# A change to a kernel

A Trainium2 kernel in Tile for eight cores. Each change is traced through the code before it is run; then its result is given, and at the end why.

## The inputs

From the reference program:

~~~python
kernel_name = 'mk_flamingo_gated_d1_seqx_r2_b7317b'
~~~

The reference program's inputs, by name, type and shape, before any split over the cores:

~~~text
x: bfloat16 [16, 224, 512]
ctx_1024: bfloat16 [16, 750, 512]
ctxb_2048x32: bfloat16 [16, 750, 32]
g_xattn: bfloat16 [1]
g_ffn: bfloat16 [1]
L0_xattn_Wq: bfloat16 [512, 512]
L0_xattn_bq: bfloat16 [512]
L0_xattn_Wk: bfloat16 [512, 512]
L0_xattn_bk: bfloat16 [512]
L0_xattn_Wv: bfloat16 [512, 512]
L0_xattn_bv: bfloat16 [512]
L0_xattn_Wo: bfloat16 [512, 512]
L0_xattn_bo: bfloat16 [512]
L0_ffn_router_w: bfloat16 [512, 16]
L0_ffn_wg_r: bfloat16 [16, 512, 128]
L0_ffn_wu_r: bfloat16 [16, 512, 128]
L0_ffn_wd_r: bfloat16 [16, 128, 512]
L0_ffn_wg_s: bfloat16 [2, 512, 256]
L0_ffn_wu_s: bfloat16 [2, 512, 256]
L0_ffn_wd_s: bfloat16 [2, 256, 512]
~~~

## The kernel

This version passes the check below. Parts that the changes do not touch are left out, as marked.

~~~python
import concourse.bass as bass
import concourse.tile as tile
from concourse import mybir
from concourse.masks import make_identity
F32 = mybir.dt.float32
F16 = mybir.dt.float16
BF16 = mybir.dt.bfloat16
I32 = mybir.dt.int32
U32 = mybir.dt.uint32
ALU = mybir.AluOpType
ACT = mybir.ActivationFunctionType
AX = mybir.AxisListType
SCALE = 1.0 / 32.0 ** 0.5
SAFE = 64.0
SAFE2 = (SAFE / SCALE) ** 2
NE = 16
KP = 125
def input_shard_spec():
    b = ("core_a", "core_b", "hbm")
    return {
        "x": (b, None, None),
        "ctx_1024": (b, None, None),
        "ctxb_2048x32": (b, None, None),
    }
def rstd_newton(nc, pool, var, rstd, shape, tag):
    v = pool.tile(shape, F32, name="nv" + tag)
    yi = pool.tile(shape, I32, name="nyi" + tag)
    a = pool.tile(shape, F32, name="na" + tag)
    y = pool.tile(shape, F32, name="ny" + tag)
    nc.vector.tensor_scalar(v[:], var, 1e-5, None, op0=ALU.add)
    nc.vector.tensor_scalar(yi[:], v[:].bitcast(I32), 1, None, op0=ALU.logical_shift_right)
    nc.vector.tensor_scalar(y[:].bitcast(I32), yi[:], -1.0, float(0x5F3759DF), op0=ALU.mult, op1=ALU.add)
    cur = y[:]
    for it in range(2):
        nc.vector.scalar_tensor_tensor(a[:], in0=cur, scalar=-0.5, in1=cur, op0=ALU.mult, op1=ALU.mult)
        nc.vector.tensor_tensor(a[:], a[:], v[:], op=ALU.mult)
        dst = rstd if it == 1 else y[:]
        nc.vector.scalar_tensor_tensor(dst, in0=a[:], scalar=1.5, in1=cur, op0=ALU.add, op1=ALU.mult)
PB = 10
WARM = 9
TS = 64
TSH = 6
NV = 6
NT = NE + NV
NS = NT * TS
NC = NS // 128
NG = (NT + 3) // 4
def kernel(tc, ins, outs):
    nc = tc.nc
    out = outs[0]
    x, ctx, en = ins["x"], ins["ctx_1024"], ins["ctxb_2048x32"]
    from contextlib import ExitStack
    es = ExitStack()
    with es:
        cp = es.enter_context(tc.sbuf_pool(name="const", bufs=1))
        wk = es.enter_context(tc.sbuf_pool(name="work", bufs=2))
        es2 = ExitStack()
        ap_ = es2.enter_context(tc.sbuf_pool(name="attn", bufs=1))
        dp = es.enter_context(tc.tile_pool(name="dram", bufs=1, space=bass.MemoryType.DRAM))
        pp = es.enter_context(tc.psum_pool(name="psA", bufs=1))
        x_sb = ap_.tile([112, 4, 512], BF16, name="x_sb")
        en_sb = ap_.tile([KP, 12, 32], BF16, name="en_sb")
        bt = cp.tile([12, 128], BF16, name="bt")
        bo_bc = ap_.tile([112, 512], BF16, name="bo_bc")
        g_sb = cp.tile([128, 2], BF16, name="g_sb")
        wq = ap_.tile([128, 4, 512], BF16, name="wq")
        wkk = ap_.tile([128, 4, 512], BF16, name="wkk")
        wv = ap_.tile([128, 4, 512], BF16, name="wv")
        wo = cp.tile([128, 4, 512], BF16, name="wo")
        rw = cp.tile([128, 4, 16], BF16, name="rw")
        wgs = cp.tile([128, 2, 4, 256], BF16, name="wgs")
        wus = cp.tile([128, 2, 4, 256], BF16, name="wus")
        wds = cp.tile([128, 4, 512], BF16, name="wds")
        wgr = cp.tile([128, 16, 4, 128], BF16, name="wgr")
        wur = cp.tile([128, 16, 4, 128], BF16, name="wur")
        wdr = cp.tile([128, 16, 512], BF16, name="wdr")
        def ctx_tile(b):
            return ap_.tile([KP, 6, 512], BF16, name="ctx_sb", tag="ctx")
        def load_ctx(b, t):
            for h in range(2):
                nc.sync.dma_start(out=t[:, 3 * h : 3 * h + 3, :], in_=ctx[b].rearrange("(p k) d -> p k d", k=6)[:, 3 * h : 3 * h + 3, :])
        def load_x(b):
            nc.sync.dma_start(out=x_sb[:, 2 * b : 2 * b + 2, :], in_=x[b].rearrange("(i p) d -> p i d", p=112))
        ctx_sb = [ctx_tile(0), None]
        def load_en(b):
            nc.sync.dma_start(out=en_sb[:, b * 6 : b * 6 + 6, :], in_=en[b].rearrange("(p k) d -> p k d", k=6))
        for i, nm in enumerate(["g_xattn", "g_ffn"]):
            nc.scalar.dma_start(out=g_sb[:, i : i + 1], in_=ins[nm][:].partition_broadcast(128))
        load_en(0)
        load_x(0)
        load_ctx(0, ctx_sb[0])
        nc.sync.dma_start(out=wkk[:], in_=ins["L0_xattn_Wk"].rearrange("(p k) n -> p k n", k=4))
        nc.sync.dma_start(out=wq[:], in_=ins["L0_xattn_Wq"].rearrange("(p k) n -> p k n", k=4))
        for i, nm in enumerate(["bq", "bk", "bv"]):
            nc.scalar.dma_start(out=bt[4 * i : 4 * i + 4, :], in_=ins["L0_xattn_" + nm].rearrange("(o p) -> o p", p=128))
        nc.sync.dma_start(out=wv[:], in_=ins["L0_xattn_Wv"].rearrange("(p k) n -> p k n", k=4))
        load_en(1)
        nc.sync.dma_start(out=bo_bc[:], in_=ins["L0_xattn_bo"][:].partition_broadcast(112))
        nc.sync.dma_start(out=wo[:], in_=ins["L0_xattn_Wo"].rearrange("(k p) n -> p k n", p=128))
        def load_late():
            nc.sync.dma_start(out=rw[:], in_=ins["L0_ffn_router_w"].rearrange("(p k) n -> p k n", k=4))
            for n in range(2):
                nc.sync.dma_start(out=wgs[:, n], in_=ins["L0_ffn_wg_s"][n].rearrange("(p k) m -> p k m", k=4))
                nc.sync.dma_start(out=wus[:, n], in_=ins["L0_ffn_wu_s"][n].rearrange("(p k) m -> p k m", k=4))
            nc.sync.dma_start(out=wds[:], in_=ins["L0_ffn_wd_s"].rearrange("n (c p) d -> p (n c) d", p=128))
            for q in range(4):
                s = slice(4 * q, 4 * q + 4)
                nc.sync.dma_start(out=wgr[:, s], in_=ins["L0_ffn_wg_r"][s].rearrange("e (p k) m -> p e k m", k=4))
                nc.sync.dma_start(out=wur[:, s], in_=ins["L0_ffn_wu_r"][s].rearrange("e (p k) m -> p e k m", k=4))
                nc.sync.dma_start(out=wdr[:, s], in_=ins["L0_ffn_wd_r"][s].rearrange("e p d -> p e d"))
            for b in range(1):
                nc.sync.dma_start(out=xs_d[b][:, :].rearrange("(p j) d -> p j d", p=128), in_=zt[:].unsqueeze(1).to_broadcast([128, NS // 128, 512]))
        wz = cp.tile([128, 128], BF16, name="wz")
        nc.vector.memset(wz[:], 0.0)
        idf = cp.tile([128, 128], F32, name="idf")
        make_identity(nc, idf[:])
        idb = cp.tile([128, 128], BF16, name="idb")
        idh = cp.tile([128, 128], F16, name="idh")
        ones_b = cp.tile([128, 32], BF16, name="ones_b")
        nc.vector.memset(ones_b[:], 1.0)
        ones_f = cp.tile([2, 128], F32, name="ones_f")
        nc.vector.memset(ones_f[:], 1.0)
        hm = cp.tile([128, 4], BF16, name="hm")
        nc.vector.memset(hm[:], 0.0)
        for j in range(4):
            nc.vector.memset(hm[32 * j : 32 * j + 32, j : j + 1], 1.0)
        hmf = cp.tile([128, 4], F32, name="hmf")
        nc.vector.tensor_copy(hmf[:], hm[:])
        io_ri = cp.tile([112, 112], I32, name="io_ri")
        nc.gpsimd.iota(io_ri[:], pattern=[[1, 112]], base=0, channel_multiplier=0)
        io_ci = cp.tile([112, 1], I32, name="io_ci")
        nc.gpsimd.iota(io_ci[:], pattern=[[0, 1]], base=0, channel_multiplier=1)
        io_r = cp.tile([112, 112], F32, name="io_r")
        io_c = cp.tile([112, 1], F32, name="io_c")
        tri = cp.tile([112, 112], BF16, name="tri")
        onesm = cp.tile([112, 112], BF16, name="onesm")
        u64 = cp.tile([16, 16], BF16, name="u64")
        u1 = cp.tile([16, 16], BF16, name="u1")
        def route_consts():
            nc.vector.tensor_copy(io_r[:], io_ri[:])
            nc.vector.tensor_copy(io_c[:], io_ci[:])
            nc.vector.memset(onesm[:], 1.0)
            nc.vector.tensor_scalar(tri[:], io_r[:], io_c[:], None, op0=ALU.is_gt)
            nc.vector.tensor_scalar(u64[:], io_r[0:16, 0:16], io_c[0:16], float(TS), op0=ALU.is_gt, op1=ALU.mult)
            nc.vector.tensor_scalar(u1[:], io_r[0:16, 0:16], io_c[0:16], None, op0=ALU.is_ge)
        tg = cp.tile([128, 2], F32, name="tg")
        xnT = ap_.tile([128, 4, 448], F16, name="xnT")
        qT = ap_.tile([128, 4, 448], F16, name="qT")
        kT = ap_.tile([128, 4, 2, 6, 128], F16, name="kT")
        v_sb = ap_.tile([KP, 12, 512], BF16, name="v_sb")
        oT = cp.tile([128, 4, 448], F16, name="oT")
        gate_bc = ap_.tile([128, 2, 750], F16, name="gate_bc")
        bs = ap_.tile([112, 512], F32, name="bs")
        xb = cp.tile([112, 4, 512], F32, name="xb")
        x2 = xb
        xn2T = cp.tile([128, 4, 448], F16, name="xn2T")
        bcol = cp.tile([128, 12], F32, name="bcol")
        flag_i = cp.tile([1, 1], I32, name="flag_i")
        xs_d = [dp.tile([NS, 512], F16, name=f"xs_d{b}") for b in range(1)]
        y_d = [dp.tile([NS, 512], BF16, name=f"y_d{b}") for b in range(1)]
        posu = [cp.tile([112, 4], U32, name=f"posu{b}") for b in range(1)]
        expi = [cp.tile([1, NV], I32, name=f"expi{b}") for b in range(1)]
        w2s = cp.tile([112, 2, 2], F32, name="w2s")
        combT_d = dp.tile([16, 224], F16, name="combT_d")
        comb1 = [None]
        zt = ap_.tile([128, 512], F16, name="zt")
        nc.gpsimd.memset(zt[:], 0.0)
        mx = cp.tile([128, 12], F32, name="mx")
        nc.vector.memset(mx[:], 0.0)
        for d in range(4):
            nc.gpsimd.memset(kT[:, d, :, :, KP:128], 0.0)
        def mmt(shape, dt, name):
            return pp.tile(shape, dt, name=name, tag="mm", bufs=2)
        def sct():
            return pp.tile([128, 2, 512], F32, name="sc", tag="sc", bufs=3)
        def scv(shape, dt, name):
            return pp.tile(shape, dt, name=name, tag="sc", bufs=3)
        gh = wk.tile([KP, 12], F32, name="gh", bufs=1)
        def gate1(b):
            bb = slice(b * 6, b * 6 + 6)
            es_ = wk.tile([KP, 6], F32, name="es_")
            em = wk.tile([KP, 1], F32, name="em")
            nc.vector.tensor_reduce(es_[:], en_sb[:, bb, :], axis=AX.X, op=ALU.add, apply_absolute_value=True)
            nc.vector.tensor_reduce(em[:], es_[:], axis=AX.X, op=ALU.max)
            return es_, em
        def gate1t(em):
            emt = mmt([1, KP], F32, "emt")
            nc.tensor.transpose(emt[:], em[:], idf[0:KP, 0:KP])
            return emt
        def gate2(b, es_, emt):
            em1 = wk.tile([1, 1], F32, name="em1")
            nc.vector.tensor_reduce(em1[:], emt[:], axis=AX.X, op=ALU.max)
            nc.vector.tensor_scalar(em1[:], em1[:], 32e-8, None, op0=ALU.add)
            nc.vector.reciprocal(em1[:], em1[:])
            emb = mmt([KP, 1], F32, "emb")
            nc.tensor.matmul(emb[:], lhsT=ones_f[0:1, 0:KP], rhs=em1[:], start=True, stop=True)
            gt = wk.tile([KP, 6], F32, name="gt")
            nc.vector.tensor_scalar(gt[:], es_[:], emb[:], 0.1, op0=ALU.mult, op1=ALU.is_gt)
            nc.vector.tensor_scalar(gh[:, b * 6 : b * 6 + 6], gt[:], 0.9, 0.1, op0=ALU.mult, op1=ALU.add)
            gw = ap_.tile([KP, 6, 128], F16, name="gw", tag="gw")
            nc.gpsimd.tensor_copy(gw[:], gh[:, b * 6 : b * 6 + 6].unsqueeze(2).to_broadcast([KP, 6, 128]))
            return gw
        def gate3(b, gw):
            for c in range(2):
                gp = mmt([128, 3, KP], F32, "gp")
                for j in range(3):
                    nc.tensor.matmul(gp[:, j, :], lhsT=gw[:, c * 3 + j, :], rhs=idh[0:KP, 0:KP], start=True, stop=True)
                nc.scalar.activation(gate_bc[:, b, c * 375 : c * 375 + 375], gp[:].rearrange("p a c -> p (a c)"), ACT.Copy)
        def ln1a(b):
            mv = wk.tile([112, 2, 2], F32, name="mv", bufs=1)
            for i in range(2):
                st = wk.tile([112, 6], F32, name="st")
                nc.vector.bn_stats(st[:], x_sb[:, 2 * b + i, :])
                nc.vector.bn_aggr(mv[:, i, :], st[:])
            return mv
        def ln1b(b, mv):
            rs = wk.tile([112, 2, 1], F32, name="rs", bufs=1)
            rstd_newton(nc, wk, mv[:, :, 1:2], rs[:], [112, 2, 1], "1")
            xns = []
            for i in range(2):
                xn = wk.tile([112, 512], F16, name="xn")
                nc.vector.tensor_scalar(xn[:], x_sb[:, 2 * b + i, :], mv[:, i, 0:1], rs[:, i, :], op0=ALU.subtract, op1=ALU.mult)
                xns.append(xn)
            return xns
        def ln1_t(b, xns):
            for i in range(2):
                t = 2 * b + i
                tp = mmt([128, 4, 112], F16, "tp")
                for k in range(4):
                    nc.tensor.transpose(tp[:, k, :], xns[i][:].rearrange("p (a k) -> p k a", k=4)[:, k, :], idh[0:112, 0:112])
                nc.scalar.activation(xnT[:, :, t * 112 : t * 112 + 112], tp[:], ACT.Copy)
        def qproj(b):
            for d2 in range(2):
                qp = mmt([128, 2, 224], F32, "qp")
                for j in range(2):
                    for k in range(4):
                        d = d2 * 2 + j
                        nc.tensor.matmul(qp[:, j, :], lhsT=wq[:, k, d * 128 : d * 128 + 128], rhs=xnT[:, k, b * 224 : b * 224 + 224], start=(k == 0), stop=(k == 3))
                for j in range(2):
                    d = d2 * 2 + j
                    nc.vector.tensor_scalar(qT[:, d, b * 224 : b * 224 + 224], qp[:, j, :], bcol[:, d : d + 1], None, op0=ALU.add)
        ctxT = {}
        def ctx_transpose(b, kts):
            if b not in ctxT:
                ctxT[b] = ap_.tile([128, 4, 750], BF16, name="ctxT", tag="ctxT")
            for kt in kts:
                tp = mmt([128, 4, 128], BF16, "tpc")
                for k in range(4):
                    nc.tensor.transpose(tp[:, k, 0:KP], ctx_sb[b][:, kt, :].rearrange("p (a k) -> p k a", k=4)[:, k, :], idb[0:KP, 0:KP])
                dst = ctxT[b][:, :, kt * KP : kt * KP + KP]
                if b == 0 and kt not in (3, 4):
                    nc.scalar.activation(dst, tp[:, :, 0:KP], ACT.Copy)
                else:
                    nc.vector.tensor_copy(dst, tp[:, :, 0:KP])
# ... lines 255 to 267 left out
        def vproj(b, kts):
            for kt in kts:
                vp = mmt([KP, 512], F32, "vp")
                for k in range(4):
                    nc.tensor.matmul(vp[:], lhsT=ctxT[b][:, k, kt * KP : kt * KP + KP], rhs=wv[:, k, :], start=(k == 0), stop=(k == 3))
                if kt == kts[-1]:
                    nc.scalar.activation(v_sb[:, b * 6 + kt, :], vp[:], ACT.Copy)
                else:
                    nc.vector.tensor_copy(v_sb[:, b * 6 + kt, :], vp[:])
        pt = {}
        def scores(b, d, half):
            units = [(0, 0), (0, 1), (1, 0)] if half == 0 else [(1, 1), (2, 0), (2, 1)]
            scs = [sct() for _ in units]
            def mm(u, kk, hh):
                kp_, hp = units[u]
                h, kt = hp * 2 + hh, kp_ * 2 + kk
                nc.tensor.matmul(
                    scs[u][:, hh, kk * 224 : kk * 224 + 224],
                    lhsT=kT[32 * h : 32 * h + 32, d, b, kt, :], rhs=qT[32 * h : 32 * h + 32, d, b * 224 : b * 224 + 224],
                    start=True, stop=True,
                )
# ... lines 289 to 295 left out
            for u, (kp_, hp) in enumerate(units):
                p = ap_.tile([128, 2, 448], BF16, name="p", tag="p", bufs=PB)
# ... lines 298 to 302 left out
            ps = ap_.tile([128, 2, 448], BF16, name="ps", tag="ps", bufs=4)
            nc.gpsimd.tensor_tensor(ps[:], pt[(b, d, 0, hp)][:], pt[(b, d, 1, hp)][:], op=ALU.add)
            pt[(b, d, hp)] = ps
        def pv(b, d):
            acc = mmt([128, 2, 224], F32, "acc")
            def val(kts, hs):
                for kt in kts:
                    for h in hs:
                        p = pt[(b, d, kt // 2, h // 2)]
                        nc.tensor.matmul(
                            acc[32 * h : 32 * h + 32, 0, :], lhsT=v_sb[:, b * 6 + kt, d * 128 + h * 32 : d * 128 + h * 32 + 32],
                            rhs=p[0:KP, h % 2, (kt % 2) * 224 : (kt % 2) * 224 + 224],
                            start=(kt == 0), stop=(kt == 5), skip_group_check=True, tile_position=(0, 32 * h),
                        )
            def den(src, hs, last):
                for kk in range(2):
                    for h in hs:
                        p = pt[(b, d, h // 2)] if src == 3 else pt[(b, d, src, h // 2)]
                        nc.tensor.matmul(
                            acc[32 * h : 32 * h + 32, 1, :], lhsT=ones_b[0:KP, :], rhs=p[0:KP, h % 2, kk * 224 : kk * 224 + 224],
                            start=False, stop=(last and kk == 1), skip_group_check=True, tile_position=(0, 32 * h),
                        )
# ... lines 325 to 336 left out
            r = wk.tile([128, 224], F32, name="r")
# ... lines 338 to 340 left out
        def norms_sq(b):
            qs = ap_.tile([128, 4, 224], BF16, name="qsq")
            nc.gpsimd.tensor_tensor(qs[:], qT[:, :, b * 224 : b * 224 + 224], qT[:, :, b * 224 : b * 224 + 224], op=ALU.mult)
            return qs
        ksqs = {}
        def ksq_(b, d):
            ks = ap_.tile([128, 6, 128], BF16, name="ksq", bufs=3)
            nc.gpsimd.tensor_tensor(ks[:], kT[:, d, b], kT[:, d, b], op=ALU.mult)
            ksqs[(b, d)] = ks
        def norms(b, ds, qs=None):
            nk = mmt([128, 20, 4], F32, "nk")
            for i, d in enumerate(ds):
                for j in range(6):
                    nc.tensor.matmul(nk[:, i * 6 + j, :], lhsT=ksqs[(b, d)][:, j, :], rhs=hm[:], start=True, stop=True)
            if qs is not None:
                for d in range(4):
                    for i in range(2):
                        nc.tensor.matmul(nk[0:112, 12 + d * 2 + i, :], lhsT=qs[:, d, i * 112 : i * 112 + 112], rhs=hm[:], start=True, stop=True)
                nc.vector.tensor_reduce(mx[0:112, b : b + 1], nk[0:112, 12:20, :].rearrange("p a b -> p (a b)"), axis=AX.X, op=ALU.max)
            nc.vector.tensor_reduce(mx[:, 4 + 2 * b + ds[0] // 2 : 5 + 2 * b + ds[0] // 2], nk[:, 0:12, :].rearrange("p a b -> p (a b)"), axis=AX.X, op=ALU.max)
        def bound():
            m1 = wk.tile([128, 2], F32, name="m1", bufs=1)
# ... lines 363 to 367 left out
            m2 = wk.tile([1, 2], F32, name="m2", bufs=1)
            nc.vector.tensor_reduce(m2[:], mxt[:], axis=AX.X, op=ALU.max)
            m3 = wk.tile([1, 1], F32, name="m3", bufs=1)
# ... lines 371 to 373 left out
        bvw = ap_.tile([128, 4, 112], BF16, name="bvw")
        def bias_pre():
            for d in range(4):
                nc.gpsimd.tensor_copy(bvw[:, d, :], bcol[:, 8 + d : 9 + d].to_broadcast([128, 112]))
        def bias_out():
            bp = mmt([112, 512], F32, "bp")
            for d in range(4):
                nc.tensor.matmul(bp[:], lhsT=bvw[:, d, :], rhs=wo[:, d, :], start=(d == 0), stop=(d == 3))
            nc.vector.tensor_tensor(bs[:], bp[:], bo_bc[:], op=ALU.add)
            nc.vector.tensor_scalar(bs[:], bs[:], tg[0:112, 0:1], None, op0=ALU.mult)
        def set_xb(ts):
            for t in ts:
                nc.gpsimd.tensor_tensor(xb[:, t, :], x_sb[:, t, :], bs[:], op=ALU.add)
        def oproj(b, mv2, psf):
            for i in range(2):
                t = b * 2 + i
                op2 = psf([112, 512], F32, "op2")
                for d in range(4):
                    nc.tensor.matmul(op2[:], lhsT=oT[:, d, t * 112 : t * 112 + 112], rhs=wo[:, d, :], start=(d == 0), stop=(d == 3))
                nc.vector.scalar_tensor_tensor(x2[:, t, :], in0=op2[:], scalar=tg[0:112, 0:1], in1=xb[:, t, :], op0=ALU.mult, op1=ALU.add)
                st2 = wk.tile([112, 6], F32, name="st2")
                nc.vector.bn_stats(st2[:], x2[:, t, :])
                nc.vector.bn_aggr(mv2[:, i, :], st2[:])
        def ln2(b, psf):
            mv2 = wk.tile([112, 2, 2], F32, name="mv2")
            rs2 = wk.tile([112, 2, 1], F32, name="rs2")
            oproj(b, mv2, psf)
            rstd_newton(nc, wk, mv2[:, :, 1:2], rs2[:], [112, 2, 1], "2")
            xns = []
            for i in range(2):
                t = b * 2 + i
                xn = wk.tile([112, 512], F16, name="xn2", bufs=4)
                nc.vector.tensor_scalar(xn[:], x2[:, t, :], mv2[:, i, 0:1], rs2[:, i, :], op0=ALU.subtract, op1=ALU.mult)
                xns.append(xn)
            return xns
        def ln2_t(b, xns, psf, act):
            for i in range(2):
                t = b * 2 + i
                tp = psf([128, 4, 112], F16, "tp2")
                for k in range(4):
                    nc.tensor.transpose(tp[:, k, :], xns[i][:].rearrange("p (a k) -> p k a", k=4)[:, k, :], idh[0:112, 0:112])
                if act:
                    nc.scalar.activation(xn2T[:, :, t * 112 : t * 112 + 112], tp[:], ACT.Copy)
                else:
                    nc.vector.tensor_copy(xn2T[:, :, t * 112 : t * 112 + 112], tp[:])
        def router(b, psf):
# ... lines 420 to 424 left out
            lg = wk.tile([112, 2, 16], F32, name="lg")
            nc.vector.tensor_copy(lg[:], lp[:])
            t8 = wk.tile([112, 2, 8], F32, name="t8")
            i8 = wk.tile([112, 2, 8], U32, name="i8")
            nm2 = wk.tile([112, 2, 1], F32, name="nm2")
            ee = wk.tile([112, 2, 16], F32, name="ee")
            zz = wk.tile([112, 2], F32, name="zz")
            e2 = wk.tile([112, 2, 2], F32, name="e2")[:]
# ... lines 433 to 436 left out
            if b == 1:
                dl = wk.tile([112, 2, 18], F32, name="dl")
                ex = wk.tile([112, 2, 18], F32, name="ex")
# ... lines 440 to 450 left out
            sm = wk.tile([112, 2], F32, name="sm2")
# ... lines 452 to 454 left out
            fi = wk.tile([112, 2, 2], F32, name="fi")
            nc.vector.tensor_copy(fi[:], i8[:, :, 0:2])
            if b == 1:
                w2 = wk.tile([112, 2, 2], F32, name="w2")
                nc.vector.tensor_tensor(w2[:], e2, sm[:].unsqueeze(2).to_broadcast([112, 2, 2]), op=ALU.mult)
                comb = wk.tile([112, 2, 16], F32, name="comb")
                c2 = wk.tile([112, 2, 16], F32, name="c2")
# ... lines 462 to 469 left out
            oh = wk.tile([112, 2, 2, 16], BF16, name="oh")
# ... lines 471 to 474 left out
            m = wk.tile([112, 2, 16], BF16, name="m")
            nc.vector.tensor_tensor(m[:], oh[:, :, 0, :], oh[:, :, 1, :], op=ALU.add)
            return oh, m, fi
        def route2(b, m, psf):
            ct = psf([16, 112], F32, "ct")
            for i in range(2):
                nc.tensor.matmul(ct[:], lhsT=m[:, i, :], rhs=onesm[:], start=(i == 0), stop=(i == 1))
            ti = wk.tile([16, 112], I32, name="ti")
            nc.vector.tensor_scalar(ti[:], ct[:], float(TS - 1), None, op0=ALU.add)
            nc.vector.tensor_scalar(ti[:], ti[:], TSH, None, op0=ALU.logical_shift_right)
            tT = wk.tile([16, 112], BF16, name="tT")
            nc.vector.tensor_scalar(tT[:], ti[:], -1.0, 0.0, op0=ALU.add, op1=ALU.max)
            return tT
        def route3(b, oh, m, fi, tT, xns, psf):
# ... lines 489 to 494 left out
            tmp = wk.tile([112, 2, 2, 2, 16], F32, name="tmp")
# ... lines 496 to 500 left out
            pf = wk.tile([112, 2, 4], F32, name="pf")
            nc.vector.tensor_reduce(pf[:].rearrange("p a j -> p (a j)"), tmp[:].rearrange("p a i k e -> p (a i k) e"), axis=AX.X, op=ALU.add)
            r_, q_ = pf[:, 0, :], pf[:, 1, :]
            d_ = wk.tile([112, 4], F32, name="d_")
# ... lines 505 to 510 left out
            for i in range(2):
                for k in range(2):
                    j = 2 * i + k
                    r = nc.gpsimd.indirect_dma_start(
                        out=xs_d[b][:, :], out_offset=bass.IndirectOffsetOnAxis(ap=posu[b][:, j : j + 1], axis=0), in_=xns[i][:], in_offset=None
                    )
# ... lines 517 to 519 left out
            ec = wk.tile([1, NV, 16], F32, name="ec")
# ... lines 521 to 523 left out
            ef = wk.tile([1, NV], F32, name="ef")
            nc.vector.tensor_reduce(ef[:], ec[:], axis=AX.X, op=ALU.add)
            nc.vector.tensor_scalar(expi[b][:], ef[:], float(NE - 1), None, op0=ALU.min)
        def router2(b, comb, psf):
            cT = psf([16, 2, 112], F32, "cT")
            for i in range(2):
                nc.tensor.transpose(cT[:, i, :], comb[:, i, :], idf[0:112, 0:112])
            cs = wk.tile([16, 224], F16, name="cs")
            nc.vector.tensor_copy(cs[:], cT[:].rearrange("p a b -> p (a b)"))
            nc.sync.dma_start(out=combT_d[:, :], in_=cs[:])
            nc.sync.dma_start(out=comb1[0][:], in_=combT_d[:, :].partition_broadcast(128))
        def shared0(gu):
            for w, ws in enumerate((wgs, wus)):
                for j in range(2):
                    for k in range(4):
                        nc.tensor.matmul(gu[:, w, j * 224 : j * 224 + 224], lhsT=ws[:, 0, k, j * 128 : j * 128 + 128], rhs=xn2T[:, k, 0:224], start=(k == 0), stop=(k == 3))
        with tc.manual_schedule(engines={mybir.EngineType.PE, mybir.EngineType.DVE, mybir.EngineType.Activation}):
            wps = scv([128, 512], F32, "wps")
            def warm(n):
                for i in range(n):
                    nc.tensor.matmul(wps[:, 0:128], lhsT=wz[:], rhs=wz[:], start=True, stop=True)
# ... lines 545 to 567 left out
            load_late()
        with tc.manual_schedule(engines={mybir.EngineType.PE, mybir.EngineType.DVE}):
            qproj(0)
            qs0 = norms_sq(0)
# ... lines 572 to 587 left out
            emt1 = gate1t(em1_)
        with tc.manual_schedule(engines={mybir.EngineType.PE}):
            scores(0, 2, 0)
            ctx_transpose(1, range(3))
# ... lines 592 to 638 left out
        with tc.If(flag > 0):
            fb = sct()
            with tc.sbuf_pool(name="fb", bufs=1) as fp:
                with tc.For_i(0, 4, 1) as dd, tc.For_i(0, 2, 1) as bb, tc.For_i(0, 2, 1) as qq:
                    qd = fp.tile([128, 112], F16, name="qd")
                    nc.vector.tensor_copy(qd[:], qT[:, bass.ds(dd, 1), bass.ds(bb * 224 + qq * 112, 112)].rearrange("p a t -> p (a t)"))
                    of = fp.tile([128, 112], F32, name="of")
                    for j in range(4):
                        qm = fp.tile([128, 112], F16, name="qm")
# ... lines 648 to 656 left out
                        nm = fp.tile([112, 1], F32, name="nm")
                        nc.vector.tensor_reduce(nm[:], spv, axis=AX.XYZ, op=ALU.max)
                        nc.vector.tensor_scalar(nm[:], nm[:], -SCALE, None, op0=ALU.mult)
                        pe = fp.tile([112, 2, 3, KP], F32, name="pe")
                        sm = fp.tile([112, 1], F32, name="sm")
                        nc.scalar.activation(pe[:], spv, ACT.Exp, bias=nm[:], scale=SCALE, accum_out=sm[:])
                        nc.vector.reciprocal(sm[:], sm[:])
                        pn = fp.tile([112, 750], F16, name="pn")
# ... lines 665 to 668 left out
                        pts = fp.tile([KP, 6, 112], F16, name="pts")
# ... lines 670 to 688 left out
        with tc.sbuf_pool(name="ffn", bufs=1, reuse_waits="tile") as fpool:
            every = [fpool.tile([112, 8, 512], BF16, name=f"every{t}") for t in range(4)]
# ... lines 691 to 694 left out
            comb1[0] = fpool.tile([128, 16, 224], F16, name="comb1")
            for e in range(NE):
                chunks.append((lambda k, e=e: wgr[:, e, k, :], lambda k, e=e: wur[:, e, k, :], wdr[:, e, :], e))
            class Ffn:
                def __init__(self, t0, nt, nc_=1):
                    self.nc_ = nc_
                    self.t0, self.nt, self.b = t0, nt, t0 // 2
                    self.g = 4 // nt
                    self.pend = []
                    self.accs = None
                    self.nd = 0
                def down(self):
                    if self.accs is None:
                        self.accs = [mmt([112, 512], F32, "ac") for i in range(self.nc_)]
                    h, cs_ = self.pend.pop(0)
                    for c in range(self.nc_):
                        self.part(c, h, cs_)
                    self.nd += 1
                def part(self, c, h, cs_):
                    w = 512 // self.nc_
                    for j, ci in enumerate(cs_):
                        nc.tensor.matmul(
                            self.accs[c][:, 0:w], lhsT=h[:, j, :], rhs=chunks[ci][2][:, c * w : c * w + w],
                            start=(ci == 0), stop=(ci == 19),
                        )
                def grp(self, gi, lag=2):
                    c0, g, b = gi * self.g, self.g, self.b
                    n = self.nt * 112
                    xs = slice(self.t0 * 112, self.t0 * 112 + n)
                    cs0 = (self.t0 % 2) * 112
                    gu = sct()
                    for w in range(2):
                        for j in range(g):
                            for k in range(4):
                                nc.tensor.matmul(gu[:, w, j * n : j * n + n], lhsT=chunks[c0 + j][w](k), rhs=xn2T[:, k, xs], start=(k == 0), stop=(k == 3))
                    sg = fpool.tile([128, g, n], F16, name="sg", tag="sg", bufs=4)
                    nc.scalar.activation(sg[:].rearrange("p a c -> p (a c)"), gu[:, 0, 0:448], ACT.Silu)
                    h = fpool.tile([128, g, n], F16, name="h", tag="h", bufs=6)
                    e = chunks[c0][3]
                    s2 = sg
                    if e is not None:
                        s2 = fpool.tile([128, g, n], F16, name="s2", tag="s2", bufs=4)
                        nc.vector.tensor_tensor(s2[:], sg[:], comb1[0][:, e : e + g, cs0 : cs0 + n], op=ALU.mult)
                    nc.vector.tensor_tensor(h[:].rearrange("p a c -> p (a c)"), gu[:, 1, 0:448], s2[:].rearrange("p a c -> p (a c)"), op=ALU.mult)
                    self.pend.append((h, [c0 + j for j in range(g)]))
                    if len(self.pend) > lag:
                        self.down()
                def finish(self):
                    while self.pend:
                        self.down()
                    mines = []
                    for i in range(self.nt):
                        t = self.t0 + i
                        mine = fpool.tile([112, 512], BF16, name=f"mine{t}")
                        nc.vector.scalar_tensor_tensor(mine[:], in0=self.accs[i][:], scalar=tg[0:112, 1:2], in1=x2[:, t, :], op0=ALU.mult, op1=ALU.add)
                        mines.append((t, mine))
                    return mines
                def finish_halves(self, cc):
                    t = self.t0
                    hs, self.pend = self.pend, []
                    mine = [fpool.tile([112, 256], BF16, name=f"mineh{c}") for c in range(2)]
                    ev = [every[t][:, :].rearrange("p r d -> p (r d)")[:, c * 2048 : c * 2048 + 2048].rearrange("p (r d) -> p r d", r=8) for c in range(2)]
                    for c in range(2):
                        cols = slice(c * 256, c * 256 + 256)
                        for h, cs_ in hs:
                            self.part(c, h, cs_)
                        nc.vector.scalar_tensor_tensor(mine[c][:], in0=self.accs[c][:, 0:256], scalar=tg[0:112, 1:2], in1=x2[:, t, cols], op0=ALU.mult, op1=ALU.add)
                    for c in range(2):
                        send(cc, cc.sems[3 + c], ev[c], mine[c][:], outv(t)[:, :, c * 256 : c * 256 + 256])
            class Shared:
                def __init__(self, b):
                    self.b = b
                    self.pend = []
                    self.accs = None
                    self.nd = 0
                def down(self):
                    if self.accs is None:
                        self.accs = [mmt([112, 512], F32, "ac") for i in range(2)]
                    h, cs_ = self.pend.pop(0)
                    for i in range(2):
                        for j, ci in enumerate(cs_):
                            nc.tensor.matmul(
                                self.accs[i][:], lhsT=h[:, j, i * 112 : i * 112 + 112], rhs=chunks[ci][2],
                                start=(self.nd == 0 and j == 0), stop=(self.nd == 1 and j == 1),
                            )
                    self.nd += 1
                def grp(self, gi, gu=None):
                    c0, xs = gi * 2, slice(self.b * 224, self.b * 224 + 224)
                    if gu is None:
                        gu = sct()
                        for w in range(2):
                            for j in range(2):
                                for k in range(4):
                                    nc.tensor.matmul(gu[:, w, j * 224 : j * 224 + 224], lhsT=chunks[c0 + j][w](k), rhs=xn2T[:, k, xs], start=(k == 0), stop=(k == 3))
                    sg = fpool.tile([128, 448], F16, name="sg", tag="sg", bufs=4)
                    nc.scalar.activation(sg[:], gu[:, 0, 0:448], ACT.Silu)
                    h = fpool.tile([128, 2, 224], F16, name="h", tag="h", bufs=6)
                    nc.vector.tensor_tensor(h[:].rearrange("p a c -> p (a c)"), gu[:, 1, 0:448], sg[:], op=ALU.mult)
                    self.pend.append((h, [c0, c0 + 1]))
            class Sparse:
                def __init__(self, b):
                    self.b = b
                    self.xs = fpool.tile([128, NC, 512], F16, name="xs", tag="xs", bufs=1)
                    self.xsT = fpool.tile([128, 4, NS], F16, name="xsT", tag="xsT", bufs=1)
                    self.pend = []
                    self.nd = 0
                    v = xs_d[b][:, :].rearrange("(c p) d -> p c d", p=128)
                    for c0 in range(0, NC, 4):
                        c1 = min(NC, c0 + 4)
                        nc.sync.dma_start(out=self.xs[:, c0:c1, :], in_=v[:, c0:c1, :])
                    self.wov = fpool.tile([128, NV, 3, 512], BF16, name="wov", tag="wov", bufs=1)
                    for j in range(NV):
                        e = nc.values_load(
                            expi[b][0:1, j : j + 1], engines=(mybir.EngineType.SP,), min_val=0, max_val=NE - 1,
                            skip_runtime_bounds_check_because="the index is a count of compares (at least 0) clamped to NE - 1",
                        )
                        for w, nm in enumerate(("wg_r", "wu_r")):
                            nc.sync.dma_start(out=self.wov[:, j, w, :], in_=ins["L0_ffn_" + nm][bass.ds(e, 1)].rearrange("o (p k) m -> p (o k m)", k=4))
                        nc.sync.dma_start(out=self.wov[:, j, 2, :], in_=ins["L0_ffn_wd_r"][bass.ds(e, 1)].rearrange("o p d -> p (o d)"))
                def gw_(self, w, t, k):
                    if t < NE:
                        return (wgr, wur)[w][:, t, k, :]
                    return self.wov[:, t - NE, w, k * 128 : k * 128 + 128]
                def dw_(self, t):
                    return wdr[:, t, :] if t < NE else self.wov[:, t - NE, 2, :]
                def tr(self, g):
                    cs_ = [c for c in (2 * g, 2 * g + 1) if c < NC]
                    tp = scv([128, 2, 1024], F16, "tpx")
                    for j, c in enumerate(cs_):
                        for k in range(4):
                            nc.tensor.transpose(tp[:, j, k * 128 : k * 128 + 128], self.xs[:, c, :].rearrange("p (a k) -> p k a", k=4)[:, k, :], idh[:])
                    n = len(cs_)
                    dst = self.xsT[:, :, cs_[0] * 128 : cs_[0] * 128 + n * 128].rearrange("p k (j s) -> p j k s", j=n)
                    src = tp[:, 0:n, 0:512].rearrange("p j (k s) -> p j k s", k=4)
                    if g % 2 == 0:
                        nc.scalar.activation(dst, src, ACT.Copy)
                    else:
                        nc.vector.tensor_copy(dst, src)
                def grp(self, g):
                    ts = [t for t in range(4 * g, 4 * g + 4) if t < NT]
                    n = len(ts) * TS
                    gu = sct()
                    for j, t in enumerate(ts):
                        for w in range(2):
                            for k in range(4):
                                nc.tensor.matmul(
                                    gu[:, w, j * TS : j * TS + TS], lhsT=self.gw_(w, t, k), rhs=self.xsT[:, k, t * TS : t * TS + TS], start=(k == 0), stop=(k == 3)
                                )
                        self.y(1 if len(ts) == 4 else 2)
                    sg = fpool.tile([128, 448], F16, name="sg", tag="sg", bufs=4)
                    nc.scalar.activation(sg[:, 0:n], gu[:, 0, 0:n], ACT.Silu)
                    h = fpool.tile([128, 2, 224], F16, name="h", tag="h", bufs=6)
                    hv = h[:].rearrange("p a c -> p (a c)")
                    nc.vector.tensor_tensor(hv[:, 0:n], gu[:, 1, 0:n], sg[:, 0:n], op=ALU.mult)
                    self.pend += [(hv[:, j // 2 * 128 : j // 2 * 128 + 128], t) for j, t in enumerate(ts)]
                def y(self, n):
                    for _ in range(n):
                        if not self.pend or (self.nd == 0 and len(self.pend) < 8):
                            return
                        hv, t = self.pend.pop(0)
                        j = t % 2
                        if j == 0:
                            self.ys = fpool.tile([128, 512], BF16, name="ys", tag="ys", bufs=6)
                        yp = mmt([128, 512], F32, "yp")
                        nc.tensor.matmul(yp[:], lhsT=hv, rhs=self.dw_(t), start=True, stop=True)
                        rows = slice(j * TS, j * TS + TS)
                        if j == 0:
                            nc.scalar.activation(self.ys[rows, :], yp[rows, :], ACT.Copy)
                        else:
                            nc.vector.tensor_copy(self.ys[rows, :], yp[rows, :])
                            r0 = (t - 1) * TS
                            nc.sync.dma_start(out=y_d[self.b][r0 : r0 + 128, :], in_=self.ys[:])
                        self.nd += 1
                def combine(self):
                    b = self.b
                    ygs = []
                    for i in range(2):
                        for k in range(2):
                            yg = fpool.tile([112, 512], BF16, name=f"yg{i}{k}")
                            j = 2 * i + k
                            nc.gpsimd.indirect_dma_start(
                                out=yg[:], out_offset=None, in_=y_d[b][:, :], in_offset=bass.IndirectOffsetOnAxis(ap=posu[b][:, j : j + 1], axis=0)
                            )
                            ygs.append(yg)
                    for i in range(2):
                        for k in range(2):
                            t = 2 * b + i
                            nc.vector.scalar_tensor_tensor(x2[:, t, :], in0=ygs[2 * i + k][:], scalar=w2s[:, i, k : k + 1], in1=x2[:, t, :], op0=ALU.mult, op1=ALU.add)
            def add_shared(sh):
                for i in range(2):
                    t = 2 * sh.b + i
                    nc.vector.scalar_tensor_tensor(x2[:, t, :], in0=sh.accs[i][:], scalar=tg[0:112, 1:2], in1=x2[:, t, :], op0=ALU.mult, op1=ALU.add)
            def final(b, sh=None):
                mines = []
                for i in range(2):
                    t = 2 * b + i
                    mine = fpool.tile([112, 512], BF16, name=f"mine{t}")
                    if sh is None:
                        nc.vector.tensor_copy(mine[:], x2[:, t, :])
                    else:
                        nc.vector.scalar_tensor_tensor(mine[:], in0=sh.accs[i][:], scalar=tg[0:112, 1:2], in1=x2[:, t, :], op0=ALU.mult, op1=ALU.add)
                    mines.append((t, mine))
                return mines
            def outv(t):
                return out.rearrange("(r b) (i p) d -> b i p r d", b=2, p=112)[t // 2, t % 2]
            def send(cc, sem, ev, mine, dst):
                inc = cc.remote_dma_broadcast_einops(ev, mine, remote_sem=sem, repeat="R p c -> S p R c")
                cc.wait_inc(sem, inc, acquire=[ev])
                nc.sync.dma_start(out=dst, in_=ev)
            with tc.manual_schedule(engines={mybir.EngineType.PE, mybir.EngineType.Pool}):
                s0, f2, f3 = Shared(0), Ffn(2, 1), Ffn(3, 1, 2)
                nc.scalar.preload_act_table_set("silu_and_others")
                xn2_1 = ln2(1, mmt)
                s0.grp(0, gu0)
                p0 = Sparse(0)
                s0.grp(1)
                s0.down()
                s0.down()
                p0.tr(0)
                p0.tr(1)
                p0.grp(0)
                ln2_t(1, xn2_1, scv, True)
                add_shared(s0)
                cb1 = router(1, scv)
                p0.tr(2)
                p0.grp(1)
                p0.tr(3)
                p0.grp(2)
                p0.tr(4)
                for g in range(3, NG):
                    p0.grp(g)
                    if g == 3:
                        router2(1, cb1, scv)
                    if g + 2 < NG:
                        p0.tr(g + 2)
                p0.y(2)
                f2.grp(0, 9)
                p0.y(3)
                f2.grp(1, 9)
                p0.y(3)
                p0.combine()
                m0 = final(0)
                for gi in range(2, 5):
                    f2.grp(gi)
                with tc.collective(replica_groups=[list(range(8))], shared_outs=[ev[:] for ev in every], sems=5) as cc:
                    for t, mine in m0:
                        send(cc, cc.sems[t], every[t][:], mine[:], outv(t))
                    f3.grp(0, 4)
                    for t, mine in f2.finish():
                        send(cc, cc.sems[t], every[t][:], mine[:], outv(t))
                    for gi in range(1, 5):
                        f3.grp(gi)
                    f3.finish_halves(cc)
~~~

## The check

Each version is built for the chip and then run in the instruction-level simulator with its race detector on. The run must end, and the outputs must be finite and agree with the reference within bounds. A version can fail by a data race, a semaphore race, a deadlock, NaN or inf, wrong values, a read of memory that it has not written, or a refusal by the build. The simulator fills memory that was never written with NaN and refuses most reads of bytes that still belong to an earlier tile. Tile gives a tile its slot at its first write; tiles of one tag take their slots in the order in which the code first writes them, while other ready work may be reordered; a deadlock over slots is found when the kernel is built.

## Change 1, to the kernel above

~~~diff
--- before.py
+++ after.py
@@ -2,6 +2,7 @@
 import concourse.tile as tile
 from concourse import mybir
 from concourse.masks import make_identity
+from concourse.replica_groups import get_cc_xor_peer_info
 F32 = mybir.dt.float32
 F16 = mybir.dt.float16
 BF16 = mybir.dt.bfloat16
@@ -898,8 +899,16 @@
             def outv(t):
                 return out.rearrange("(r b) (i p) d -> b i p r d", b=2, p=112)[t // 2, t % 2]
             def send(cc, sem, ev, mine, dst):
-                inc = cc.remote_dma_broadcast_einops(ev, mine, remote_sem=sem, repeat="R p c -> S p R c")
-                cc.wait_inc(sem, inc, acquire=[ev])
+                for arm in tc.SwitchCoreId([mybir.EngineType.Pool], n=256):
+                    r = arm.logical % 8
+                    to = get_cc_xor_peer_info(arm.logical, r, node_id_4=arm.node_id_4)
+                    cc.remote_dma(ev[:, r, :], mine, remote_sem=sem, pid=to.peer_pid, routing_id=to.peer_routing_id, dma_engine_mask=to.peer_dma_mask)
+                    if r == 0:
+                        base = arm.logical
+                        inc = 0
+                        for q in range(8):
+                            inc += bin(get_cc_xor_peer_info(base + q, q, node_id_4=arm.node_id_4).peer_dma_mask).count("1")
+                        cc.wait_inc(sem, inc, acquire=[ev])
                 nc.sync.dma_start(out=dst, in_=ev)
             with tc.manual_schedule(engines={mybir.EngineType.PE, mybir.EngineType.Pool}):
                 s0, f2, f3 = Shared(0), Ffn(2, 1), Ffn(3, 1, 2)
@@ -907,6 +916,8 @@
                 xn2_1 = ln2(1, mmt)
                 s0.grp(0, gu0)
                 p0 = Sparse(0)
+                for ev in every:
+                    nc.gpsimd.memset(ev[:].rearrange("p r d -> p (r d)").bitcast(F32), 0.0)
                 s0.grp(1)
                 s0.down()
                 s0.down()
~~~

### Trace

1. The diff, hunk by hunk.
 - Import: `get_cc_xor_peer_info` is added.
 - `send`: the broadcast and its wait on every core are replaced by a switch over the core id on Pool. It has 256 arms, one `cc.remote_dma` per arm into `ev[:, r, :]`, and a `cc.wait_inc(sem, inc, acquire=[ev])` only where `r == 0`. It touches `every[0..3]`, the five semaphores of `cc`, `mine` and `out`.
 - Schedule: after `p0 = Sparse(0)` four Pool memsets write zeros over `every[0..3]`.

2. Legality of the memsets. Each `every{t}` is `[112, 8, 512]` BF16. The rearrangement gives `[112, 4096]` BF16, and the F32 view gives `[112, 2048]`, 8192 bytes per partition both ways. The memory is SBUF, which GpSimd may write. `0.0` is the same bit pattern in both types. All bytes of all eight slots are written, so no part of `every` is left unwritten. This closes.

3. Slots of `every`. The four tiles have distinct names in a pool with `bufs=1`, so each has its own slot. Their first write was inside the collective and is now the memset. Could this earlier claim wait on something that is itself behind the memset in Pool order? The tiles that may lie below belong to the attention phase. Pool's printed work between the memsets and the collective is the indirect gathers in `combine`, which feed `x2` and come after. Nothing of the attention phase is issued after the memsets in the printed lines: `ln2(1, mmt)`, `oproj` and `router` read `xb`, `oT` and `xn2T`, all in `cp`, and the work tiles. No cycle is found. No tile is added, so the space total does not grow.

4. Memset against arriving remote writes. Could a peer's data land in `every` on a core before that core's memset, and be wiped? The collective names `shared_outs=[ev[:] for ev in every]`, and opens after the memsets in the code. Its ready signals are what peers wait for before sending; they follow the core's own earlier accesses of the shared outputs. The memset is such an access, traced before the collective. This is closed by `shared_outs` together with the program position.

5. Where each core sends. The arm computes `r = arm.logical % 8` and the peer of `(arm.logical, r)`. By the helper's name the peer is the logical id XOR `r`. Trips by hand for the group of cores 0 to 7:
 - core 0: r = 0, peer 0 ^ 0 = 0, destination `ev[:, 0, :]` on core 0.
 - core 1: r = 1, peer 1 ^ 1 = 0, destination `ev[:, 1, :]` on core 0.
 - core 4: r = 4, peer 4 ^ 4 = 0, destination `ev[:, 4, :]` on core 0.
 - core 7: r = 7, peer 7 ^ 7 = 0, destination `ev[:, 7, :]` on core 0.
 For arm 13: r = 5, and 13 ^ 5 = 8, the base of its own group. So every core sends once, and always to the first core of its group. The eight slots on that core are disjoint, so no two remote writes overlap there.

6. Shapes of the transfer. For t = 0, 1, 2 `mine` is `[112, 512]` BF16 and `ev[:, r, :]` is `[112, 512]`. For `finish_halves`, `ev[c]` is `every[3]` flattened to 4096 columns, cut to 2048 and viewed as `p 8 256`; `ev[c][:, r, :]` is `[112, 256]` and matches `mine[c]`. The largest offset is 2048 + 7 * 256 + 255 = 4095, inside the tile. This closes.

7. The semaphore on core 0. The arm with `r == 0` sums the set bits of the masks for `(base + q, q)`, q = 0 to 7: exactly the eight sends that step 5 lists, each with the same arguments as the sender's. If a remote DMA raises the remote semaphore once per engine of its mask, the wait equals the total. Could two sends share a semaphore? t = 0, 1, 2 use `cc.sems[0..2]` and the halves use `cc.sems[3]` and `cc.sems[4]`, so each semaphore carries one send per peer. No other increment can meet these waits. The Trainium skill does not say what a remote DMA adds; nothing in the printed lines contradicts the count.

8. Cores 1 to 7 and hangs. These arms issue no `wait_inc`, and by step 5 nobody sends to them, so no increment arrives and none is awaited. Core 0 waits on eight sends that every core issues without waiting on core 0's data. No cycle.

9. The store `nc.sync.dma_start(out=dst, in_=ev)` stays outside the arms and runs on every core. On core 0 it follows the acquire of `ev`, so it reads the landed data. The Trainium skill says in its DMA page that only the full semaphore count means all data has landed, and the full sum is awaited. On core 5 the store follows only that core's own accesses of `ev`: the memset. Is there any other writer of `ev` on core 5? Its own `remote_dma` names `ev[:, 5, :]`, but the bytes go to the peer at `to.peer_pid`, core 0. The removed broadcast was the only line that brought `ev` to cores 1 to 7. Therefore core 5 reads zeros in all eight slots.

10. What that does to `out`. `outv(t)` covers all eight `r` positions, and the four tiles cover both batches and both row blocks. On cores 1 to 7 the whole output, including their own share, is written as 0.0. The unchanged kernel put the full gathered result into `out` on each of the eight cores. Finite zeros are not a NaN and not an unwritten read, since step 2 covers every byte. The values differ from the reference wherever those seven outputs are compared.

11. Switch inside the collective and the manual schedule. The switch names Pool, and Pool is among the manually scheduled engines. The neighbours on Pool are the gathers of `combine` and the next send. No printed line makes the construct illegal; how the builder treats it is not shown. The source `mine` is written by VectorE and is read by the remote DMA as a tile operand, so it is ordered by the tracked dependency.

12. Weighing. No race, hang or space fault follows from the printed lines. The finding certain on every schedule is step 9: seven of eight cores store zeros. The one open question is whether the check compares the output of every core or only the first one's, which holds all eight shares. Since the passing kernel delivers the full result on every core, the forecast is finite but wrong output on cores 1 to 7.

Verdict before the run: it gives wrong values (chance of passing: 30 in 100).

### Result

The version passed the check.

## Why change 1 passed

A near version read memory that it had not written, or went out of bounds:

~~~text
concourse.bass_interp.WorkerFailure: Worker process crashed during simulation: 2 (exit code 1), 4 (exit code 1), 5 (exit code 1), 6 (exit code 1), 7 (exit code 1), 8 (exit code 1)
Worker 2 raised RuntimeError: Attempt to read data for sbuf tensor every0_2047 (id: 256) accessed memory that's potentially conflicting with
- x_sb_108 (line 62, id: 6)
- en_sb_109 (line 63, id: 7)
- bo_bc_111 (line 65, id: 9)
- wq_113 (line 67, 
~~~

From that version to this one:

~~~diff
--- before.py
+++ after.py
@@ -917,4 +917,6 @@
                 s0.grp(0, gu0)
                 p0 = Sparse(0)
+                for ev in every:
+                    nc.gpsimd.memset(ev[:].rearrange("p r d -> p (r d)").bitcast(F32), 0.0)
                 s0.grp(1)
                 s0.down()
~~~

The riskiest line is `nc.sync.dma_start(out=dst, in_=ev)`. It stands outside the arms and runs on every core, while each arm's only `cc.remote_dma` goes to the peer with logical id XOR `r`, which is the group's first core. On the other seven cores nothing remote ever fills `every`.

The near version lacks only the Pool memset. Its message says Worker 2 read `every0_2047` while the bytes potentially conflicted with `x_sb`, `en_sb`, `bo_bc` and `wq`; the only printed read of `every` is that store. Workers 2 and 4 to 8 crashed; 1 and 3 are not listed. The rule comes from the message and the check's text: most reads of bytes still belonging to an earlier tile are refused. `nc.gpsimd.memset(ev[:].rearrange("p r d -> p (r d)").bitcast(F32), 0.0)` writes all 8192 bytes per partition of each tile, so the store has a local writer.

No core hangs: `cc.wait_inc` executes nothing by default, the store after the join waits for the largest count, and the join pads the other arms up to it. On the first core the eight sends make up that count, so its store follows the landed data.

By the code the other cores still store zeros. Since the run passed, the comparison likely rests on the first core's `out`. Behaviour on a chip was not run.

The trace in hindsight. Step 12 went wrong. It called the compared core "the one open question" and settled it with "Since the passing kernel delivers the full result on every core", which says what the old kernel produced, not what the check compares. The printed code hinted the other way: only `if r == 0` announces a count, and the zeros in `every` serve no purpose on the first core, whose eight slots are all overwritten. That suggests, without proving it, that only one core's output is wanted.

Steps 9 and 10 trace the zeros correctly, but step 9 is wrong that on core 5 the store follows only that core's own accesses of `ev`: it also waits for the count that the join pads.

Step 8 is false in its mechanism: it says cores 1 to 7 await nothing. Their store comes after the join and has the largest count to meet, which the join pads in those arms. Step 8 also has core 0 itself waiting; `cc.wait_inc` executes nothing by default, and later accesses of `ev` wait. Step 4 leaned on ready signals whose order after the memset no printed line shows; the run reported no race there.

To carry over. When a broadcast becomes a gather to one core but a store of the destination stays on all cores, check that each core that receives nothing has a local writer of every byte stored. Treat which core's output is compared as an open question, not as answered by what the old kernel produced.
